# A change to a kernel

A Trainium2 kernel in raw Bass. Each change is traced through the code before it is run; then its result is given, and at the end why.

## The inputs

From the reference program:

~~~python
kernel_name = 'mk_sandwich_d1_jaxref_r4_043234'
_drawn_inputs = setup_inputs
def setup_inputs(seed: int=0):
    np.random.seed(seed)
    _w = jnp.asarray
    def _L0_attn_setup():
        import jax, jax.numpy as jnp
        import numpy as np
        D_MODEL = 256
        N_HEADS = 32
        HEAD_DIM = D_MODEL // N_HEADS
        EPS = 1e-05
        key = jax.random.key(seed)
        ks = jax.random.split(key, 6)
        B, S = (2, 512)
        scale = 1.0 / np.sqrt(D_MODEL)
        return {'x': jax.random.normal(ks[0], (B, S, D_MODEL), dtype=jnp.float32), 'Wqkv_w': jax.random.normal(ks[1], (3 * D_MODEL, D_MODEL), dtype=jnp.float32) * scale, 'Wqkv_b': jax.random.normal(ks[2], (3 * D_MODEL,), dtype=jnp.float32) * 0.01, 'gn_w': jnp.ones((D_MODEL,), dtype=jnp.float32), 'gn_b': jnp.zeros((D_MODEL,), dtype=jnp.float32), 'out_w': jax.random.normal(ks[3], (D_MODEL, D_MODEL), dtype=jnp.float32) * scale, 'out_b': jax.random.normal(ks[4], (D_MODEL,), dtype=jnp.float32) * 0.01}
    _L0_attn_in = _L0_attn_setup()
    def _L0_ffn_setup():
        import jax, jax.numpy as jnp
        import numpy as np
        TOP_K = 2
        def _ffn(x, gw, uw, dw):
            return jax.nn.silu(x @ gw.T) * (x @ uw.T) @ dw.T
        key = jax.random.key(seed)
        ks = jax.random.split(key, 8)
        w = lambda k, shape: jax.random.normal(k, shape, jnp.float32) * 0.02
        return dict(x=jax.random.normal(ks[0], (4, 512, 256), jnp.float32), gate_w=w(ks[1], (8, 256)), expert_gate=w(ks[2], (8, 704, 256)), expert_up=w(ks[3], (8, 704, 256)), expert_down=w(ks[4], (8, 256, 704)), shared_gate=w(ks[5], (704, 256)), shared_up=w(ks[6], (704, 256)), shared_down=w(ks[7], (256, 704)))
    _L0_ffn_in = _L0_ffn_setup()
    _d = {'L0_attn_x': _L0_attn_in['x'], 'L0_attn_Wqkv_w': _L0_attn_in['Wqkv_w'], 'L0_attn_Wqkv_b': _L0_attn_in['Wqkv_b'], 'L0_attn_gn_w': _L0_attn_in['gn_w'], 'L0_attn_gn_b': _L0_attn_in['gn_b'], 'L0_attn_out_w': _L0_attn_in['out_w'], 'L0_attn_out_b': _L0_attn_in['out_b'], 'L0_ffn_gate_w': _L0_ffn_in['gate_w'], 'L0_ffn_expert_gate': _L0_ffn_in['expert_gate'], 'L0_ffn_expert_up': _L0_ffn_in['expert_up'], 'L0_ffn_expert_down': _L0_ffn_in['expert_down'], 'L0_ffn_shared_gate': _L0_ffn_in['shared_gate'], 'L0_ffn_shared_up': _L0_ffn_in['shared_up'], 'L0_ffn_shared_down': _L0_ffn_in['shared_down']}
    _x0 = _d['L0_attn_x']
    _d['L0_attn_x'] = jax.random.normal(jax.random.fold_in(jax.random.key(seed), 1), (8, 512, 256), dtype=_x0.dtype)
    del _x0
    return _d
def setup_inputs(seed=0):
    import zlib
    import numpy as np
    out = dict(_drawn_inputs(seed))
    spreads = {'L0_attn_gn_w': (1.0, 0.2), 'L0_attn_gn_b': (0.0, 0.1)}
    factors = {}
    for name, (base, spread) in spreads.items():
        noise = np.random.default_rng([zlib.crc32(name.encode()), seed]).standard_normal(out[name].shape)
        drawn = base * np.exp(spread * noise) if base else spread * noise
        out[name] = jnp.asarray(drawn.astype(out[name].dtype))
    for name, factor in factors.items():
        out[name] = (out[name] * factor).astype(out[name].dtype)
    return out
~~~

## The kernel

This version passes the check below. Parts that the changes do not touch are left out, as marked.

~~~python
from contextlib import ExitStack
import concourse.bass as bass
from concourse import mybir
F32 = mybir.dt.float32
F16 = mybir.dt.float16
I32 = mybir.dt.int32
BF16 = mybir.dt.bfloat16
ALU = mybir.AluOpType
ACT = mybir.ActivationFunctionType
AX = mybir.AxisListType
P = 128
B, S, D = 8, 512, 256
HD = 8
TOK = B * S
NT = S // P
KD = D // P
E = 8
F = 704
FC = 6
GU = 2 * F
GJ = GU // P
TW = 256
TT = TW // P
NTILE = 2 * TOK // TW + E - 1
NCOL = NTILE * TT
NTB = TOK // P
EPS = 1e-5
X_SCALE = 2.0 ** 11
SLOT_GU = 2 * KD * GU
SLOT_DN = FC * 2 * D
NSLOT = E + 1
NPRE = 7
ORDER = [("ctx",), ("G", 0), ("ctx_out",), ("G", 1), ("channel_stats",), ("H", 0), ("group_mean",), ("G", 2), ("H", 1), ("D", 0),
# ... lines 34 to 40 left out
START = [(-1, "busy", 12), (-1, "ln1_stats"), (-1, "busy", 4), (-1, "ln1_apply"), (-1, "turn1"), (-1, "busy", 14), (-1, "turn1_out"), (-1, "q"), (-1, "q_out"), (-1, "kv", 0),
         (-1, "kv_out", 0), (0, "prep_max", 0), (-1, "kv", 1), (0, "prep_max", 1), (-1, "kv_out", 1), (-1, "kv", 2), (0, "prep_max", 2),
         (-1, "kv_out", 2), (-1, "kv", 3), (0, "prep_diag"), (-1, "kv_out", 3), (-1, "state"), (-1, "state_out"), (0, "ctx"),
         (0, "ctx_out"), (0, "prep_spread"), (0, "channel_stats"), (0, "busy", 9), (0, "ln1_stats"), (0, "group_mean"), (0, "busy", 9), (0, "group_var"),
         (0, "busy", 8), (0, "ln1_apply"), (0, "turn1"), (0, "ctx_norm"), (0, "prep_scale"), (0, "turn1_out"), (0, "prep", 0), (0, "prep", 1), (0, "out"),
         (0, "lno_stats"), (0, "q"), (0, "prep", 2), (0, "lno_apply"), (0, "q_out"), (0, "busy", 10), (0, "kv", 0), (0, "kv_out", 0), (0, "kv", 1),
         (0, "kv_out", 1), (0, "kv", 2), (0, "kv_out", 2), (0, "x2"), (0, "ln2_apply"), (0, "kv", 3), (0, "turn2"), (0, "kv_out", 3),
         (0, "state"), (0, "xhl"), (0, "state_out"), (0, "rows2"), (0, "logits"), (0, "prep", 3), (0, "logits_out")]
PE_FIRST, PE_SECOND = tuple(range(B)), (0, B - 1)
def turned_before(b, by_pe):
    n = sum(c < b for c in by_pe)
    return n, b - n
FIRST_HALF = ("ln1_stats", "ln1_apply", "turn1", "turn1_out", "q", "q_out", "kv", "kv_out", "state", "state_out")
LAST_ORDER = [("ctx",), ("G", 0), ("ctx_out",), ("G", 1), ("channel_stats",), ("H", 0), ("group_mean",), ("H", 1), ("G", 2), ("group_var",),
         ("G", 3), ("H", 2), ("G", 4), ("ctx_norm",), ("H", 3), ("H", 4), ("out",), ("route_probs", 0), ("G", 5), ("lno_stats",),
         ("D", 0), ("G", 6), ("H", 5), ("G", 7), ("D", 1), ("D", 2), ("lno_apply",), ("G", 8), ("route_top1", 0), ("D", 3), ("H", 6),
         ("x2",), ("H", 7), ("D", 4), ("H", 8), ("D", 5), ("ln2_apply",), ("route_top2", 0), ("H", 9), ("D", 6), ("G", 9), ("D", 7),
         ("turn2",), ("G", 10), ("xhl",), ("H", 10), ("rows2",), ("G", 11), ("D", 8), ("logits",), ("D", 9), ("logits_out",), ("D", 10),
         ("H", 11), ("route_probs", 1), ("D", 11)]
TAIL = [("route_top1", 1), ("route_top2", 1), ("G", 0), ("H", 0), ("route_slots",), ("G", 1), ("G", 2), ("H", 1), ("D", 0), ("G", 3),
         ("D", 1), ("route_order",), ("G", 4), ("G", 5), ("H", 2), ("G", 6), ("G", 7), ("route_positions",), ("H", 3), ("route_table",),
         ("H", 4), ("G", 8), ("D", 2), ("one_hots", 0), ("G", 9), ("H", 5), ("H", 6), ("invert", 0), ("one_hots", 1), ("H", 7),
         ("invert", 1), ("D", 3), ("D", 4), ("one_hots", 2), ("invert", 2), ("one_hots", 3), ("H", 8), ("invert", 3), ("one_hots", 4),
         ("invert", 4), ("one_hots", 5), ("D", 5), ("invert", 5), ("G", 10), ("one_hots", 6), ("D", 6), ("H", 9), ("D", 7), ("invert", 6),
         ("one_hots", 7), ("invert", 7), ("G", 11), ("route_indices",), ("H", 10), ("D", 8), ("H", 11), ("D", 9), ("D", 10), ("D", 11)]
LATE = {divmod(17 * (s - NPRE) + at, FC): (kind, s, part)
        for s in range(NPRE, NSLOT)
        for at, kind, part in ((0, "max", 0), (2, "max", 1), (4, "max", 2), (6, "diag", 0), (7, "spread", 0), (8, "scale", 0),
                               (9, "prep", 0), (11, "prep", 1), (13, "prep", 2), (15, "prep", 3))}
GROUP = 4
DONE = [min(GROUP * b + 11, NTILE) for b in range(B)]
CTX, GMEAN, GVAR, OUT, TURN1, QU, TURN2, STATE, LOGIT = 0, 2, 3, 4, 6, 8, 14, 16, 17
KV_USES = [10, 11, 12, 13]
BANK = {CTX: 0, CTX + 1: 1, GMEAN: 2, GVAR: 3, OUT: 0, OUT + 1: 1, TURN1: 2, TURN1 + 1: 3, QU: 2, QU + 1: 3,
        10: 0, 11: 1, 12: 2, 13: 3, TURN2: 0, TURN2 + 1: 1, STATE: 2, LOGIT: 3}
USES_FIRST = [TURN1, TURN1 + 1, QU, QU + 1] + KV_USES + [STATE]
USES_SECOND = [CTX, CTX + 1, GMEAN, GVAR, OUT, OUT + 1, TURN2, TURN2 + 1, LOGIT]
TERMS = [(k, hw, hx) for k in range(KD) for hw, hx in ((0, 0), (0, 1), (1, 0))]
USES = {"ctx": (CTX, CTX + 1), "group_mean": (GMEAN,), "group_var": (GVAR,), "out": (OUT, OUT + 1), "turn1": (TURN1, TURN1 + 1), "q": (QU, QU + 1),
        "turn2": (TURN2, TURN2 + 1), "state": (STATE,), "logits": (LOGIT,)}
PROGRAM = [(step[0], step[1:]) for step in START]
PROGRAM += [(b, step) for b in range(1, B - 1) for step in ORDER if b < NPRE or not step[0].startswith("prep")]
PROGRAM += [(B - 1, step) for step in LAST_ORDER]
BANK_USES = [(b, n) for b, step in PROGRAM if not (step[0] == "turn1" and b + 1 not in PE_FIRST or step[0] == "turn2" and b not in PE_SECOND) for n in ((KV_USES[step[1]],) if step[0] == "kv" else USES.get(step[0], ()))]
def build(nc, x_in, gu_in, dn_in, wqkv_in, wout_in, cols_in, out):
    xf = x_in.rearrange("b s d -> (b s) d")
    of = out.rearrange("b s d -> (b s) d")
    with ExitStack() as ctx:
        def sb(name, cols, dt=F32, parts=P):
            return ctx.enter_context(nc.sbuf_tensor(name, [parts, cols], dt))
        def sem(name):
            return ctx.enter_context(nc.semaphore(name))
        xn2_d = nc.dram_tensor("xn2_d", (TOK, D + E), F32, kind="Internal").ap()
        x2_d = nc.dram_tensor("x2_d", (TOK, D), F32, kind="Internal").ap()
        acc_d = nc.dram_tensor("acc_d", (TOK + TT * P, D), F32, kind="Internal").ap()
        wgu = sb("wgu", NSLOT * SLOT_GU, F16)
        wdn = sb("wdn", NSLOT * SLOT_DN, F16)
        att = sb("att", 5120)
        xres = att[:, 0:1024].rearrange("p (t d) -> p t d", t=NT)
        xn = att[:, 1024:2048].rearrange("p (t d) -> p t d", t=NT)
        kv = att[:, 1024:3072].rearrange("p (t c) -> p t c", t=NT)
# ... lines 102 to 112 left out
        NB = 6
# ... lines 114 to 118 left out
        pick_f = wgu[:, 2 * SLOT_GU:].bitcast(F32)[:, 0:NB * P].rearrange("p (n m) -> p n m", n=NB)
        silu = sb("silu", 2 * TW)
        hf = sb("hf", 2 * TW)
        hT = sb("hT", (FC * 2 - 1) * TW, F16)
        ysb = sb("ysb", TT * D)
        ident = sb("ident", P)
# ... lines 125 to 160 left out
        def rt(n):
            return attw[:, 256 * n:256 * n + 256]
        r_p, r_t, r_o1, r_o2, r_m, r_c, r_s, r_x = (rt(n) for n in range(8))
        PART = ((0, NTB - NT), (NTB - NT, NTB))
        def part_of(a, n, per=E):
            return a[:, PART[n][0] * per:PART[n][1] * per]
        OHB, POOL_H = 4, 1
        OHG = NTB // OHB
        OHR = 4
        oh_lo = [(wdn[:, (E - 1) * SLOT_DN + n * 1024:(E - 1) * SLOT_DN + (n + 1) * 1024] if n < OHR - 1 else attw[:, 2048:2560].bitcast(F16)).rearrange(
            "p (m h c) -> p m h c", m=2, h=OHB) for n in range(OHR)]
        OHI = 2 * OHB * NCOL
        OHS = 5
# ... lines 174 to 187 left out
        ps = [ctx.enter_context(nc.psum_tensor(f"ps{i}", [P, 512], F32)) for i in range(8)]
# ... lines 189 to 252 left out
        hi_made = sem("hi_made")
        lo_made = sem("lo_made")
# ... lines 255 to 294 left out
        def wait(eng, s, value):
            if not (isinstance(value, int) and value <= 0):
                eng.wait_ge(s, value)
        def slot_gu(slot, h, k, j, n=1):
            return wgu[:, bass.ds(slot * SLOT_GU + ((h * KD + k) * GJ + j) * P, n * P)]
        def slot_dn(slot, c, h):
            return wdn[:, bass.ds(slot * SLOT_DN + (h * FC + c) * D, D)]
        def piece_of(slot, h, n):
            if n < KD:
                at = slot * SLOT_GU + (h * KD + n) * GU
                return wgu[:, at:at + GU]
            at = slot * SLOT_DN + (h * FC + (n - KD) * FC // 2) * D
            return wdn[:, at:at + FC // 2 * D]
        def staged(gu, dn, n):
            return gu[:, n * GU:(n + 1) * GU] if n < KD else dn[:, (n - KD) * FC // 2 * D:(n - KD + 1) * FC // 2 * D]
        def scale_of(slot, n, lo=0, hi=P):
            return sc[lo:hi, bass.ds(slot * 4 + n, 1)]
        def x1_ready(eng, b):
            n, m = turned_before(b, PE_FIRST)
            if b in PE_FIRST:
                eng.wait_ge(xq_lo, KD * (n + 1))
            else:
                eng.wait_ge(x1_turned, 16 * NT * (m + 1))
        def x2_count(b):
            n, m = turned_before(b, PE_SECOND)
            return (xhl_made, KD * (n + 1)) if b in PE_SECOND else (x2_turned, 16 * NT * (m + 1))
        def x2_ready(eng, b):
            eng.wait_ge(*x2_count(b))
        def passed(eng):
            eng.sem_inc(wait_passed, 1)
        READ = {LOGIT: (logits_made, 1, 1), STATE: (state_made, 1, 1), GMEAN: (gmean_made, 1, 1), GVAR: (gvar_made, 1, 1)}
# ... lines 326 to 328 left out
        def y_bank(u, tt):
            return y_ps[u][:, tt * D:(tt + 1) * D]
        def att_bank(n):
            return att_ps[BANK[n]]
# ... lines 333 to 345 left out
        def use_done(eng, b, n):
            eng.wait_ge(att_done, BANK_USES.index((b, n)) + 1)
        NG = 4
        block = ctx.enter_context(nc.Block())
        @block.sync
        def _(sp):
            def load_x(b):
                sp.dma_start(xn, xf[bass.ds(b * S, S), :].rearrange("(t p) d -> p t d", p=P)).then_inc(x_loaded, 16)
# ... lines 354 to 357 left out
            def load_stage(s, gu, dn):
                sp.dma_start(gu, gu_in[s]).then_inc(stage_loaded, 16)
                sp.dma_start(dn, dn_in[s]).then_inc(stage_loaded, 16)
            def stage_slot(s):
                sp.wait_ge(prep_lo, s * NG)
                load_stage(s, stg_gu, stg_dn)
            def turn1(b):
                sp.wait_ge(rows1_made, turned_before(b, PE_FIRST)[1] + 1)
                use_done(sp, b - 2, KV_USES[NT - 1])
                for t in range(NT):
                    sp.dma_start_transpose(xq.rearrange("p h k s -> p (h k) s")[:, :, t * P:(t + 1) * P],
                                           rows1[:, t].rearrange("p h d -> p (h d)")).then_inc(x1_turned, 16)
            def turn2(b):
                sp.wait_ge(rows2_made, b + 1)
                if b > 1:
                    sp.wait_ge(gu_done, 2 * FC * (b - 1))
                for t in range(NT):
                    sp.dma_start_transpose(xhl_v[b % 2].rearrange("p h k s -> p (h k) s")[:, :, t * P:(t + 1) * P],
                                           rows2[:, t].rearrange("p h d -> p (h d)")).then_inc(x2_turned, 16)
            def batch(b):
# ... lines 378 to 381 left out
                sp.dma_start(xres, xf[bass.ds(b * S, S), :].rearrange("(t p) d -> p t d", p=P)).then_inc(xres_loaded, 16)
                if b < B - 1 and b + 1 not in PE_FIRST:
                    turn1(b + 1)
                sp.wait_ge(x2_made, b + 1)
                sp.dma_start(x2_d[bass.ds(b * S, S), :].rearrange("(t p) d -> p t d", p=P), xres).then_inc(x2_stored, 16)
                if not isinstance(b, int) or b > 0:
                    store_shared(2 * b - 2)
                if b in PE_SECOND:
# ... lines 390 to 392 left out
                sp.dma_start(xn2_d[bass.ds(b * S, S), 0:D].rearrange("(t p) d -> p t d", p=P),
                             rows2.rearrange("p t h d -> p t (h d)").bitcast(F32)).then_inc(xn2_stored, 16)
                if not isinstance(b, int) or b < B - 1:
                    if not isinstance(b, int) or b < B - 2:
                        use_done(sp, b, STATE)
                        load_x(b + 2)
                    if b < NPRE:
                        stage_slot(b + 1)
                if not isinstance(b, int) or b > 0:
                    store_shared(2 * b - 1)
            def store_shared(t):
                sp.wait_ge(y_made, (t + 3) * TT)
                sp.dma_start(acc_d[bass.ds(t * TW, TW), :].rearrange("(t p) d -> p t d", p=P),
                             ysb[:, :].rearrange("p (t d) -> p t d", t=TT)).then_inc(y_stored, 16)
            load_stage(0, stg_gu, stg_dn)
# ... lines 408 to 424 left out
            def batch_rows(src, n):
                return src[n * S:(n + 1) * S, :].rearrange("(p t) d -> p t d", t=NT)
            def turn_x(i):
                r = i % 2
                sp.wait_ge(xg_loaded[r], 16 * (i + 2 - r))
                sp.wait_ge(gu_done, FC * (2 * B - 2 if i < 2 else 2 * B + i - 1))
                for t in range(TT):
                    sp.dma_start_transpose(xt16[:, r].rearrange("p h k s -> p (h k) s")[:, :, t * P:(t + 1) * P],
                                           xg[:, r, t, 0:D].bitcast(F16)).then_inc(xt_turned[r], 16)
            def load_mid(b):
                if b > 0:
                    sp.wait_ge(out_stored, 16 * b)
                sp.dma_start(x2_mid, batch_rows(x2_d, b)).then_inc(x2_loaded, 16)
                sp.wait_ge(scattered, 16 * TT * DONE[b])
                sp.dma_start(y_mid, batch_rows(acc_d, b)).then_inc(acc_loaded, 16)
            def store_mid(b):
                sp.wait_ge(out_made, b + 1)
                sp.dma_start(batch_rows(of, b), x2_mid).then_inc(out_stored, 16)
            for i in range(NTILE):
# ... lines 444 to 449 left out
                b, n = divmod(i - E - GROUP, GROUP)
                if b > 0 and n == 0:
                    store_mid(b - 1)
                if b >= 0 and n == 1:
                    load_mid(b)
            sp.wait_ge(scattered, 16 * TT * NTILE)
# ... lines 456 to 463 left out
        def _(pool):
# ... lines 465 to 471 left out
            g.iota(iota_i, pattern=[[1, P]], base=0, channel_multiplier=0).then_inc(link_p, 1)
            pool.wait_ge(link_p, 7)
            g.affine_select(out=ident[:, :], in_=ident[:, :], compare_op=ALU.not_equal, fill=1.0, base=0,
                            pattern=[[-1, P]], channel_multiplier=1).then_inc(const_made, 1)
            g.affine_select(out=upper[:, :], in_=upper[:, :], compare_op=ALU.is_gt, fill=0.0, base=0,
                            pattern=[[1, P]], channel_multiplier=-1).then_inc(const_made, 1)
            m3 = mask[:, :].rearrange("p (h c) -> p h c", c=HD)
            g.affine_select(out=m3, in_=m3, compare_op=ALU.is_ge, fill=0.0, base=0,
                            pattern=[[-HD, P // HD], [0, HD]], channel_multiplier=1).then_inc(link_p, 1)
            pool.wait_ge(link_p, 8)
            g.affine_select(out=m3, in_=m3, compare_op=ALU.is_ge, fill=0.0, base=HD - 1,
                            pattern=[[HD, P // HD], [0, HD]], channel_multiplier=-1).then_inc(const_made, 1)
            g.tensor_copy(iota16[:, :], iota_i).then_inc(const_made, 1)
            g.iota(lohi_i[:, 0:NTB], pattern=[[P, NTB]], base=0, channel_multiplier=1).then_inc(link_p, 1)
            g.iota(posi[:, 0:E], pattern=[[-1, E]], base=E, channel_multiplier=0).then_inc(link_p, 1)
            pool.wait_ge(link_p, 10)
            g.tensor_copy(tokf[:, :], lohi_i[:, 0:NTB]).then_inc(const_made, 1)
            g.tensor_copy(rev[:, :], posi[:, 0:E]).then_inc(const_made, 1)
            g.tensor_copy(row_i[:, 0:1], lohi_i[:, 0:1]).then_inc(const_made, 1)
            def root(n, b, cols):
                pool.wait_ge(ve_made[n], b + 1)
                g.tensor_tensor(rstd[n][:, 0:cols], ve[n][:, 0:cols], mhalf[:, 0:cols], ALU.pow).then_inc(rstd_made[n], 1)
            def make_pick():
                g.memset(pick_f, 1.0).then_inc(pick_link, 1)
                pool.wait_ge(pick_link, 1)
                g.affine_select(out=pick_f, in_=pick_f, compare_op=ALU.is_ge, fill=0.0, base=0,
                                pattern=[[-3, NB], [0, P]], channel_multiplier=1).then_inc(pick_link, 1)
                pool.wait_ge(pick_link, 2)
                g.affine_select(out=pick_f, in_=pick_f, compare_op=ALU.is_ge, fill=0.0, base=2,
                                pattern=[[3, NB], [0, P]], channel_multiplier=-1).then_inc(pick_link, 1)
                pool.wait_ge(pick_link, 3)
                g.tensor_copy(bias_blocks, pick_f.rearrange("p n m -> p (n m)")).then_inc(pick_made, 1)
            for b, step in PROGRAM:
                if step[0] == "ln1_stats":
                    if b < 0:
                        make_pick()
                    root(LN1, b + 1, NT)
                if step[0] == "ctx_norm":
                    root(GN, b, KD)
                if step[0] == "lno_stats":
                    root(LNO, b, NT)
                if step[0] == "x2":
                    root(LN2, b, NT)
            for step in TAIL:
                if step[0] == "one_hots":
                    pool.wait_ge(remainders_made, 1)
                    if step[1] == 0:
                        pool.wait_ge(prep_lo, NPRE * NG)
                        x1_ready(pool, B - 1)
                    wait(pool, onehot_used, step[1] - OHR + 1)
                    for h in range(OHB - POOL_H, OHB):
                        j = OHB * step[1] + h
                        for m in range(2):
                            n = m * NTB + j
                            ins = g.tensor_scalar(oh_lo[step[1] % OHR][:, m, h, :], iota16[:, :], lof[:, n:n + 1], tokf[:, j:j + 1], ALU.is_equal, ALU.mult)
                        ins.then_inc(onehot_lo_made, 1)
            pool.wait_ge(idx_made, 2)
            pool.wait_ge(xn2_stored, B * 16)
            pool.wait_ge(comb_stored, 16)
            def gather_x(i, r, first):
                if not first:
                    pool.wait_ge(xt_turned[r], 16 * (i - r))
                    pool.wait_ge(yw_made, i - 1)
                    pool.wait_ge(xg_loaded[r], 16 * (i - r))
                g.tensor_copy(idxc[:, 2 * r:2 * r + 2], idx[:, bass.ds(i * TT, TT)]).then_inc(idxc_made, 1)
                pool.wait_ge(idxc_made, i + 1)
                passed(pool)
                for t in range(TT):
                    g.indirect_dma_start(xg[:, r, t, :], None, xn2_d[:, :],
                                         bass.IndirectOffsetOnAxis(ap=idxc[:, 2 * r + t:2 * r + t + 1], axis=0)).then_inc(xg_loaded[r], 16)
            def scatter(i):
                pool.wait_ge(y_made, (2 * B + i + 3) * TT)
                wait(pool, scattered, 16 * TT * i)
                g.tensor_copy(idxc[:, 4:6], idx_s[:, bass.ds(i * TT, TT)]).then_inc(idxs_made, 1)
                pool.wait_ge(idxs_made, i + 1)
                passed(pool)
                for t in range(TT):
                    g.indirect_dma_start(acc_d, bass.IndirectOffsetOnAxis(ap=idxc[:, 4 + t:5 + t], axis=0), ysb[:, t * D:(t + 1) * D], None,
                                         compute_op=ALU.add).then_inc(scattered, 16)
            def mid_root(b):
                pool.wait_ge(cmb_ve, b + 1)
                g.tensor_tensor(rstd[0][:, :], ve[0][:, :], mhalf[:, :], ALU.pow).then_inc(cmb_rstd, 1)
            gather_x(0, 0, True)
            gather_x(1, 1, True)
            pool.wait_ge(y_stored, 16 * (2 * B + 1))
            pool.wait_ge(spare_rows, 16)
            gather_x(2, 0, False)
            for i in range(E + GROUP):
                gather_x(i + 3, (i + 1) % 2, False)
                scatter(i)
            with pool.Fori(0, B - 2) as b:
                for j in range(GROUP):
                    i = GROUP * b + E + GROUP + j
# ... lines 565 to 572 left out
            for h in range(2):
                pool.wait_ge(cmb_ve, B + h)
                g.tensor_tensor(rstd[1 + h][:, 0:2], ve[1 + h][:, 0:2], mhalf[:, 0:2], ALU.pow).then_inc(cmb_rstd, 1)
        @block.scalar
        def _(act):
# ... lines 578 to 581 left out
            act.wait_ge(wscale_made, 1)
            def weight_hi(lo, hi):
                a.activation(wqkvT[:, 0, :, lo:hi], early[:, :, lo:hi], ACT.Copy, scale=colv[:, 12:13]).then_inc(w_hi_made, 1)
            weight_hi(0, D)
            def gate_up(t, c, slot):
                q = t * FC + c
                act.wait_ge(gu_done, q + 1)
                passed(act)
                if c < FC - 1:
                    a.activation(silu[:, c % 2 * TW:(c % 2 + 1) * TW], gu_ps[c % 2][:, 0:TW], ACT.Silu,
                                 scale=scale_of(slot, 0)).then_inc(silu_made, 1)
                else:
                    a.activation(silu[64:P, TW:2 * TW], gu_ps[1][0:64, 0:TW], ACT.Silu,
                                 scale=scale_of(slot, 0, 0, 64)).then_inc(silu_made, 1)
            def hidden_hi(t, c):
                q = t * FC + c
                act.wait_ge(h_made, q + 3)
                act.wait_ge(dn_done, q + 1)
                h = hf[:, c % 2 * TW:(c % 2 + 1) * TW]
                o = hT[:, c * 2 * TW:c * 2 * TW + TW]
                if c < FC - 1:
                    a.copy(o, h).then_inc(hi_made, 1)
                else:
                    a.copy(o[0:64], h[64:P])
                    a.copy(o[64:P], h[64:P]).then_inc(hi_made, 1)
            def y_out(t, u, slot, routed=None):
                act.wait_ge(dn_done, FC + (t + 1) * FC)
                if routed is None:
                    act.wait_ge(y_stored, 16 * (t + 1))
                else:
                    wait(act, scattered, 16 * TT * routed)
                    act.wait_ge(yw_made, routed + 1)
                passed(act)
                for tt in range(TT):
                    by = scale_of(slot, 2) if routed is None else yw[:, TT * u + tt:TT * u + tt + 1]
                    ins = a.activation(ysb[:, tt * D:(tt + 1) * D], y_bank(u, tt), ACT.Copy, scale=by)
                    ins.then_inc(y_made, 1)
            def ffn_step(kind, n, t0, slot):
                t, c = t0 + n // FC, n % FC
                if kind == "H":
                    gate_up(t, c, slot)
                    if n > 0:
                        hidden_hi(t0 + (n - 1) // FC, (n - 1) % FC)
                    if n == 2 * FC - 1:
                        hidden_hi(t, c)
                elif kind == "D" and c == FC - 1:
                    y_out(t, 0, slot)
            def prep(s, n, gu, dn):
                act.wait_ge(scale_made, s + 1)
                wait(act, prep_lo, s * NG)
                a.activation(piece_of(s, 0, n), staged(gu, dn, n), ACT.Copy, scale=pw[:, 4 + n // KD:5 + n // KD]).then_inc(prep_hi, 1)
            def route_probs(n):
                act.wait_ge(diff_made, n + 1)
                a.activation(part_of(r_p, n), part_of(r_t, n), ACT.Exp).then_inc(exp_made, 1)
            for b, step in PROGRAM:
# ... lines 637 to 639 left out
                if kind == "route_probs":
                    route_probs(step[1])
                if kind == "turn1" and b + 1 not in PE_FIRST:
                    m = turned_before(b + 1, PE_FIRST)[1]
                    act.wait_ge(xn_made, b + 2)
# ... lines 645 to 696 left out
            def lay_out(i, c):
                kind, s, n = LATE.get((i, c), ("", 0, 0)) if isinstance(i, int) else ("", 0, 0)
                if kind == "prep":
                    prep(s, n, *((stg_gu, stg_dn) if s < E else (last_gu, last_dn)))
            def mid(b, n, c):
                if b is not None and n == 2 and c >= 2:
                    if c == 2:
                        act.wait_ge(cmb_nmr, b + 1)
                        passed(act)
                    row = y_mid[:, c - 2, :]
                    ins = a.activation(row, row, ACT.Identity, bias=cmb_shift[0][:, c - 2:c - 1], scale=rstd[0][:, c - 2:c - 1])
                    if c == FC - 1:
                        ins.then_inc(cmb_norm, 1)
# ... lines 710 to 724 left out
            def expert_of(i):
                return act.value_load(eid[0:1, bass.ds(i, 1)], min_val=1, max_val=E)
# ... lines 727 to 746 left out
        def _(pe):
# ... lines 748 to 750 left out
            def gate_up(t, c, slot, x, x_sem, x_count):
                q = t * FC + c
                if c == 0:
                    pe.wait_ge(x_sem, x_count)
                pe.wait_ge(h_made, q + 1)
                halves = ((c, 0), (5 + c, TW)) if c < FC - 1 else ((GJ - 1, 0),)
                for j, at in halves:
                    o = gu_ps[c % 2][:, at:at + TW]
                    for n, (k, hw, hx) in enumerate(TERMS):
                        ins = te.matmul(o, slot_gu(slot, hw, k, j), x(hx, k), start=(n == 0), stop=(n == len(TERMS) - 1))
                ins.then_inc(gu_done, 1)
            def down(t, u, c, slot, tiles_out=2):
                q = t * FC + c
                if c == 0:
                    pe.wait_ge(y_made, (t + tiles_out) * TT)
                pe.wait_ge(lo_made, q + 3)
                for tt in range(TT):
                    def h(hl):
                        at = (c * 2 + hl) * TW + tt * P
                        return hT[:, at:at + P]
# ... lines 771 to 774 left out
                ins.then_inc(dn_done, 1)
            def ffn_step(kind, n, t0, b):
                t, c = t0 + n // FC, n % FC
                if kind == "G":
                    u = n // FC
                    if t == 0 and c == 0:
                        pe.wait_ge(prep_lo, NG)
                    gate_up(t, c, 0, lambda h, k: xhl_v[t // 2 % 2][:, h, k, u * TW:(u + 1) * TW], *x2_count(t // 2))
                elif kind == "D":
                    down(t, 0, c, 0)
            def spread(s):
                pe.wait_ge(diag_made, s + 2)
                wait(pe, max_read, s + 1)
                te.matmul(max_ps[:, 0:2 * P], ones16[:, :], diag[:, :], start=True, stop=True).then_inc(max_spread, 1)
            def turn(b, n, rows, made, count):
                pe.wait_ge(made, count)
                for k in range(KD):
                    bank_ready(pe, b, n + k)
                    for t in range(NT):
                        ins = te.transpose(att_bank(n + k)[:, t * P:(t + 1) * P], rows[:, t, k * P:(k + 1) * P], ident[:, :])
                    ins.then_inc(att_done, 1)
            def keep_busy(n):
                cols = ones16[:, :].rearrange("p (o m) -> p o m", o=1).to_broadcast([P, 4, P])
                for _ in range(n):
                    te.matmul(gu_ps[1][:, :].rearrange("p (o m) -> p o m", o=4), ones16[:, :], cols, start=True, stop=True)
# ... lines 800 to 900 left out
            def routed(i, r, slot, before, later=None):
                t = 2 * B + i
                def gu(c):
                    kind, s, n = LATE.get((i, c), ("", 0, 0)) if isinstance(i, int) else ("", 0, 0)
                    if c == 0 and isinstance(i, int) and i < E:
                        pe.wait_ge(prep_lo, NG * (max(i + 1, NPRE - 1) + 1))
                    gate_up(t, c, slot, lambda h, k: xt16[:, r, h, k, :], xt_turned[r], 16 * (i + 2 - r))
                    if kind == "spread":
                        spread(s)
                gu(0)
                if before is not None:
                    down(t - 1, 1 - r, 3, before)
                gu(1)
                if before is not None:
                    down(t - 1, 1 - r, 4, before)
                gu(2)
                if before is not None:
                    down(t - 1, 1 - r, 5, before)
                after = later() if later else None
                gu(3)
                down(t, r, 0, slot, 2 if isinstance(i, int) and i == 0 else 1)
                gu(4)
                down(t, r, 1, slot)
# ... lines 924 to 926 left out
            def expert_of(i):
                return pe.value_load(eid[0:1, bass.ds(i, 1)], min_val=1, max_val=E)
# ... lines 929 to 951 left out
        def _(dve):
            v = nc.vector
            dve.sem_inc(h_made, 2)
            dve.sem_inc(lo_made, 2)
            def weight_max():
                dve.wait_ge(wqkv_staged, 16)
                v.tensor_reduce(mx[:, 0:1], early, AX.XY, ALU.max, apply_absolute_value=True).then_inc(setup_link, 1)
                dve.wait_ge(gate_loaded, 16)
                v.tensor_reduce(mx[:, 1:2], gateT, AX.X, ALU.max, apply_absolute_value=True).then_inc(setup_link, 1)
                dve.wait_ge(const_made, 7)
                dve.wait_ge(setup_link, 2)
                v.tensor_scalar(diag[:, 0:P], ident[:, :], mx[:, 0:1], None, ALU.mult)
                v.tensor_scalar(diag[:, P:2 * P], ident[:, :], mx[:, 1:2], None, ALU.mult).then_inc(diag_made, 1)
# ... lines 965 to 979 left out
            def split_bias():
                def bl(ins):
                    ins.then_inc(bias_link, 1)
                    bias_links[0] += 1
                    dve.wait_ge(bias_link, bias_links[0])
# ... lines 985 to 988 left out
                for n in range(3):
                    bl(v.tensor_copy(bias16, bias_rest))
                    ins = v.tensor_copy(parts[:, :, n], bias16)
                    if n < 2:
                        bl(ins)
                        bl(v.tensor_tensor(bias_rest, bias_rest, parts[:, :, n], ALU.subtract))
                    else:
                        ins.then_inc(bias_split, 1)
            def spread_bias():
                dve.wait_ge(pick_made, 1)
                dve.wait_ge(bias_turned, 1)
                blocks = bias_blocks[0:3 * NB].rearrange("p (n m) -> p n m", n=NB)
                rows = max_ps[0:3 * NB, 2 * P:3 * P].rearrange("p (o m) -> p o m", o=1).to_broadcast([3 * NB, NB, P])
                v.tensor_tensor(blocks, rows, blocks, ALU.mult).then_inc(bias_made, 1)
            def weight_lo(n, lo, hi):
                dve.wait_ge(w_hi_made, n + 1)
                v.scalar_tensor_tensor(out=wqkvT[:, 1, :, lo:hi], in0=early[:, :, lo:hi], scalar=colv[:, 12:13], in1=wqkvT[:, 0, :, lo:hi],
                                       op0=ALU.mult, op1=ALU.subtract).then_inc(w_lo_made, 1)
            def gate_halves():
                v.tensor_scalar(gate16[:, 0:KD * E], gateT, colv[:, 14:15], None, ALU.mult).then_inc(gate_made, 1)
                dve.wait_ge(gate_made, 1)
                v.scalar_tensor_tensor(out=gate16[:, KD * E:], in0=gateT, scalar=colv[:, 14:15], in1=gate16[:, 0:KD * E],
                                       op0=ALU.mult, op1=ALU.subtract).then_inc(gate_made, 1)
                dve.wait_ge(setup_loaded, 16)
            links = [0]
            def linked(ins):
                ins.then_inc(link_v, 1)
                links[0] += 1
                dve.wait_ge(link_v, links[0])
            def stats(src, b, n):
                for t in range(NT):
                    ins = v.bn_stats(st6[n][:, 6 * t:6 * t + 6], src(t))
                linked(ins)
                for t in range(NT):
                    ins = v.bn_aggr(mv[n][:, 2 * t:2 * t + 2], st6[n][:, 6 * t:6 * t + 6])
                linked(ins)
                v.tensor_scalar(ve[n][:, :], mv[n].rearrange("p (t s) -> p t s", s=2)[:, :, 1], EPS, None, ALU.add).then_inc(ve_made[n], 1)
            def normalise(rows, n):
                for t in range(NT):
                    ins = v.tensor_scalar(rows[:, t, :], rows[:, t, :], mv[n][:, 2 * t:2 * t + 1], rstd[n][:, t:t + 1], ALU.subtract, ALU.mult)
                return ins
            def gate_up(t, c, slot):
                q = t * FC + c
                dve.wait_ge(silu_made, q + 1)
                dve.wait_ge(lo_made, q + 1)
                lo = 0 if c < FC - 1 else 64
                up = gu_ps[c % 2][:, TW:2 * TW] if c < FC - 1 else gu_ps[1][64:P, 0:TW]
                v.scalar_tensor_tensor(out=hf[lo:P, c % 2 * TW:(c % 2 + 1) * TW], in0=up, scalar=scale_of(slot, 1, lo, P),
                                       in1=silu[lo:P, c % 2 * TW:(c % 2 + 1) * TW], op0=ALU.mult, op1=ALU.mult).then_inc(h_made, 1)
            def hidden_lo(t, c):
                q = t * FC + c
                dve.wait_ge(hi_made, q + 1)
                h = hf[:, c % 2 * TW:(c % 2 + 1) * TW]
                hi = hT[:, c * 2 * TW:c * 2 * TW + TW]
                if c < FC - 1:
                    lo = hT[:, c * 2 * TW + TW:(c + 1) * 2 * TW]
                    v.tensor_tensor(lo, h, hi, ALU.subtract).then_inc(lo_made, 1)
                else:
                    v.tensor_tensor(hi[64:P], h[64:P], hi[64:P], ALU.subtract).then_inc(lo_made, 1)
            def ffn_step(kind, n, t0, slot):
                if kind == "H":
                    gate_up(t0 + n // FC, n % FC, slot)
                    if n > 0:
                        hidden_lo(t0 + (n - 1) // FC, (n - 1) % FC)
                    if n == 2 * FC - 1:
                        hidden_lo(t0 + n // FC, n % FC)
            def prep_max(s, n, gu, dn):
                if s < E:
                    dve.wait_ge(stage_loaded, 32 * (s + 1))
                else:
                    dve.wait_ge(last_loaded, 32)
                part = staged(gu, dn, n) if n < KD else dn
                v.tensor_reduce(mx[:, n:n + 1], part, AX.X, ALU.max, apply_absolute_value=True).then_inc(mx_made, 1)
            def prep_diag(s):
                dve.wait_ge(mx_made, 3 * s + 3)
                dve.wait_ge(max_spread, s + 1)
                v.tensor_scalar(diag[:, 0:P], ident[:, :], mx[:, 0:1], None, ALU.mult).then_inc(diag_half, 1)
                v.tensor_scalar(diag[:, P:2 * P], ident[:, :], mx[:, 2:3], None, ALU.mult)
                dve.wait_ge(diag_half, s + 1)
                v.scalar_tensor_tensor(out=diag[:, 0:P], in0=ident[:, :], scalar=mx[:, 1:2], in1=diag[:, 0:P], op0=ALU.mult, op1=ALU.max).then_inc(diag_made, 1)
            def prep_scale(s, l2):
                dve.wait_ge(max_spread, s + 2)
# ... lines 1071 to 1081 left out
            def prep(s, n, gu, dn):
                dve.wait_ge(prep_hi, s * NG + n + 1)
                v.scalar_tensor_tensor(out=piece_of(s, 1, n), in0=staged(gu, dn, n), scalar=pw[:, 4 + n // KD:5 + n // KD], in1=piece_of(s, 0, n),
                                       op0=ALU.mult, op1=ALU.subtract).then_inc(prep_lo, 1)
            rlinks = [0]
            def rl(ins):
                ins.then_inc(rt_link, 1)
                rlinks[0] += 1
                dve.wait_ge(rt_link, rlinks[0])
            def te8(a):
                return a.rearrange("p (t e) -> p t e", e=E)
            def by_tile(a):
                return a.rearrange("p (t o) -> p t o", o=1).to_broadcast([P, a.shape[-1], E])
            ends, base_, start = (small[:, 128 + 8 * n:136 + 8 * n] for n in range(3))
            one8 = small[:, 184:192]
            def route(kind, n):
# ... lines 1098 to 1102 left out
                def first_of(dst, top):
                    rl(v.tensor_reduce(top, te8(pr), AX.X, ALU.max))
                    rl(v.tensor_tensor(te8(xx), te8(pr), by_tile(top), ALU.is_equal))
                    rl(v.tensor_tensor(te8(xx), te8(xx), rev_b, ALU.mult))
                    rl(v.tensor_reduce(mr, te8(xx), AX.X, ALU.max))
                    rl(v.tensor_tensor(te8(dst), rev_b, by_tile(mr), ALU.is_equal))
                if kind == "route_probs":
                    dve.wait_ge(logits_made, B - 1 + n)
                    rl(v.tensor_reduce(ms, te8(lg), AX.X, ALU.max))
                    v.tensor_tensor(te8(df), te8(lg), by_tile(ms), ALU.subtract).then_inc(diff_made, 1)
                if kind == "route_top1":
                    dve.wait_ge(exp_made, n + 1)
# ... lines 1115 to 1135 left out
            for b, step in PROGRAM:
# ... lines 1137 to 1144 left out
                if kind == "ln1_apply":
                    dve.wait_ge(rstd_made[LN1], b + 2)
                    normalise(xn, LN1).then_inc(xn_made, 1)
                    if b < 0:
                        weight_scale()
                        weight_lo(0, 0, D)
                if kind == "turn1" and b + 1 not in PE_FIRST:
                    dve.wait_ge(rows1_hi, turned_before(b + 1, PE_FIRST)[1] + 1)
                    v.scalar_tensor_tensor(out=rows1[:, :, 1, :], in0=xn, scalar=X_SCALE, in1=rows1[:, :, 0, :], op0=ALU.mult, op1=ALU.subtract).then_inc(rows1_made, 1)
                if kind == "turn1_out" and b + 1 in PE_FIRST:
                    for k in range(KD):
                        dve.wait_ge(xq_hi, KD * turned_before(b + 1, PE_FIRST)[0] + k + 1)
                        v.scalar_tensor_tensor(out=xq[:, 1, k, :], in0=att_bank(TURN1 + k)[:, :], scalar=X_SCALE, in1=xq[:, 0, k, :],
                                               op0=ALU.mult, op1=ALU.subtract).then_inc(xq_lo, 1)
                    if b < 0:
                        weight_lo(1, D, 3 * D)
# ... lines 1161 to 1168 left out
                if kind == "prep_max":
                    prep_max(b, step[1], stg_gu, stg_dn)
                    if b == 0 and step[1] == 0:
                        spread_bias()
                        gate_halves()
# ... lines 1174 to 1207 left out
                    def out_row(t):
                        if t % 2 == 0:
                            use_done(dve, b, OUT + t // 2)
                        return att_bank(OUT + t // 2)[:, t % 2 * D:(t % 2 + 1) * D]
# ... lines 1212 to 1226 left out
                if kind == "xhl" and b in PE_SECOND:
                    for k in range(KD):
                        dve.wait_ge(hi_x_made, KD * turned_before(b, PE_SECOND)[0] + k + 1)
                        v.scalar_tensor_tensor(out=xhl_v[b % 2][:, 1, k, :], in0=att_bank(TURN2 + k)[:, :], scalar=X_SCALE, in1=xhl_v[b % 2][:, 0, k, :],
                                               op0=ALU.mult, op1=ALU.subtract).then_inc(xhl_made, 1)
                if kind == "rows2":
                    dve.wait_ge(rows2_hi, b + 1)
                    v.scalar_tensor_tensor(out=rows2[:, :, 1, :], in0=xres, scalar=X_SCALE, in1=rows2[:, :, 0, :], op0=ALU.mult, op1=ALU.subtract).then_inc(rows2_made, 1)
            for step in TAIL:
                kind = step[0]
# ... lines 1237 to 1326 left out
            def ll(ins):
                ins.then_inc(late_link, 1)
                late_links[0] += 1
                dve.wait_ge(late_link, late_links[0])
            def lay_out(i, c):
                kind, s, n = LATE.get((i, c), ("", 0, 0)) if isinstance(i, int) else ("", 0, 0)
                stage = (stg_gu, stg_dn) if s < E else (last_gu, last_dn)
                if kind == "max":
                    prep_max(s, n, *stage)
                if kind == "diag":
                    prep_diag(s)
                if kind == "scale":
                    prep_scale(s, ll)
                if kind == "prep":
                    prep(s, n, *stage)
            def ml(ins, b, n):
                ins.then_inc(mid_link, 1)
                dve.wait_ge(mid_link, 2 * b + n)
                passed(dve)
            def row_stats(rows, at, lo, hi):
                for t in range(lo, hi):
                    ins = v.bn_stats(st6[at][:, 6 * t:6 * t + 6], rows[:, t, :])
                return ins
            def row_means(at, n):
                for t in range(n):
                    ins = v.bn_aggr(mv[at][:, 2 * t:2 * t + 2], st6[at][:, 6 * t:6 * t + 6])
                return ins
            def row_var(at, n):
                v.tensor_scalar(ve[at][:, 0:n], mv[at].rearrange("p (t s) -> p t s", s=2)[:, 0:n, 1], EPS, None, ALU.add).then_inc(cmb_ve, 1)
            def row_shift(at, n):
                v.scalar_tensor_tensor(out=cmb_shift[at][:, 0:n], in0=mv[at].rearrange("p (t s) -> p t s", s=2)[:, 0:n, 0], scalar=-1.0,
                                       in1=rstd[at][:, 0:n], op0=ALU.mult, op1=ALU.mult).then_inc(cmb_nmr, 1)
# ... lines 1359 to 1399 left out
            def expert_of(i):
                return dve.value_load(eid[0:1, bass.ds(i, 1)], min_val=1, max_val=E)
# ... lines 1402 to 1415 left out
            def el(ins):
                ins.then_inc(end_link, 1)
                end_links[0] += 1
                dve.wait_ge(end_link, end_links[0])
# ... lines 1420 to 1434 left out
    def f32(name):
        return _np.asarray(inputs[name])
    def gate_up(g, u):
        g, u = (w.T.reshape(KD, P, F) for w in (g, u))
        n5 = 5 * P
        w = _np.concatenate([g[:, :, :n5], u[:, :, :n5], g[:, :, n5:], u[:, :, n5:]], axis=2)
        return w.transpose(1, 0, 2).reshape(P, KD * GU)
    def down(d):
        w = d.T
        w = _np.concatenate([w, w[5 * P:]], axis=0)
        return w.reshape(FC, P, D).transpose(1, 0, 2).reshape(P, FC * D)
    def by_partition(w):
        return w.T.reshape(KD, P, -1).transpose(1, 0, 2).reshape(P, -1)
# ... lines 1448 to 1460 left out
def kernel(**inputs):
# ... lines 1462 to 1466 left out
    for name, a in _laid_out(inputs).items():
        a = _np.ascontiguousarray(a)
        arrays[f"in_{name}"] = a
        args.append(nc.dram_tensor(f"in_{name}", a.shape, mybir.dt.from_np(a.dtype), kind="ExternalInput").ap())
    args.append(nc.dram_tensor("out_x", (B, S, D), F32, kind="ExternalOutput").ap())
# ... lines 1472 to 1475 left out
~~~

## The check

Each version is built for the chip and then run in the instruction-level simulator with its race detector on. The run must end, and the outputs must be finite and agree with the reference within bounds. A version can fail by a data race, a semaphore race, a deadlock, NaN or inf, wrong values, a read of memory that it has not written, or a refusal by the build. The simulator fills memory that was never written with NaN and refuses most reads of bytes that still belong to an earlier tile.

## Change 1, to the kernel above

~~~diff
--- before.py
+++ after.py
@@ -68,6 +68,7 @@
         for at, kind, part in ((0, "max", 0), (2, "max", 1), (4, "max", 2), (6, "diag", 0), (7, "spread", 0), (8, "scale", 0),
                                (9, "prep", 0), (11, "prep", 1), (13, "prep", 2), (15, "prep", 3))}
 GROUP = 4
+POOL_LO = (2 * B - 4, 2 * B - 3)
 DONE = [min(GROUP * b + 11, NTILE) for b in range(B)]
 CTX, GMEAN, GVAR, OUT, TURN1, QU, TURN2, STATE, LOGIT = 0, 2, 3, 4, 6, 8, 14, 16, 17
 KV_USES = [10, 11, 12, 13]
@@ -501,7 +502,27 @@
                                 pattern=[[3, NB], [0, P]], channel_multiplier=-1).then_inc(pick_link, 1)
                 pool.wait_ge(pick_link, 3)
                 g.tensor_copy(bias_blocks, pick_f.rearrange("p n m -> p (n m)")).then_inc(pick_made, 1)
+            def hidden_lo(t, c):
+                q = t * FC + c
+                if t not in POOL_LO:
+                    return
+                pool.wait_ge(hi_made, q + 1)
+                pool.wait_ge(lo_made, q + 2)
+                h = hf[:, c % 2 * TW:(c % 2 + 1) * TW]
+                hi = hT[:, c * 2 * TW:c * 2 * TW + TW]
+                if c < FC - 1:
+                    lo = hT[:, c * 2 * TW + TW:(c + 1) * 2 * TW]
+                    g.tensor_tensor(lo, h, hi, ALU.subtract).then_inc(lo_made, 1)
+                else:
+                    g.tensor_tensor(hi[64:P], h[64:P], hi[64:P], ALU.subtract).then_inc(lo_made, 1)
+                    pool.wait_ge(lo_made, q + 3)
             for b, step in PROGRAM:
+                if step[0] == "H":
+                    t0, n = 2 * b - 2, step[1]
+                    if n > 0:
+                        hidden_lo(t0 + (n - 1) // FC, (n - 1) % FC)
+                    if n == 2 * FC - 1:
+                        hidden_lo(t0 + n // FC, n % FC)
                 if step[0] == "ln1_stats":
                     if b < 0:
                         make_pick()
@@ -1037,6 +1058,8 @@
                                        in1=silu[lo:P, c % 2 * TW:(c % 2 + 1) * TW], op0=ALU.mult, op1=ALU.mult).then_inc(h_made, 1)
             def hidden_lo(t, c):
                 q = t * FC + c
+                if isinstance(t, int) and t in POOL_LO:
+                    return
                 dve.wait_ge(hi_made, q + 1)
                 h = hf[:, c % 2 * TW:(c % 2 + 1) * TW]
                 hi = hT[:, c * 2 * TW:c * 2 * TW + TW]
~~~

### Trace

1. The diff, hunk by hunk.
- Module level: `POOL_LO = (2 * B - 4, 2 * B - 3)`, which is (12, 13) for B = 8.
- Pool block: a new `hidden_lo` waits on `hi_made` and `lo_made`, reads `hf` and `hT` hi, writes `hT` lo (or `hi[64:P]`), and increments `lo_made`. It is called from "H" steps of PROGRAM.
- DVE block: `hidden_lo` returns at once for t in (12, 13). This removes a wait on `hi_made`, a subtract and an increment.

2. Which steps are affected? Pool uses `t0 = 2 * b - 2`. START has no "H" step. Batch 1 gives tiles 0 and 1, and batch 6 gives 10 and 11, so all of these return early. Batch 7 gives 12 and 13, in LAST_ORDER. TAIL tiles are 14 and 15 if the same numbering continues (`FC * (2 * B - 2 ...)` in `turn_x` agrees). Pool therefore performs q = 72..83: for n = 1..11 it performs index n-1, and for n = 11 also index 11. That is twelve subtracts, and DVE skips the same twelve through the same `n > 0` and `n == 2 * FC - 1` rules. None is lost or doubled.

3. Does `lo_made` keep its values? `dve.sem_inc(lo_made, 2)` makes the count q+3 after unit q.
- First trip: DVE's q = 71 brings 74. Pool's q = 72 waits `q + 2` = 74, then brings 75.
- Middle: q = 77 (c = 5) waits 79, brings 80 and waits 80. q = 78 waits 80 and brings 81.
- Last: q = 83 waits 85 and brings 86.

Handback: DVE's q = 84 subtract runs at n = 1 of tiles 14/15, after `gate_up` for q = 85, whose `dve.wait_ge(lo_made, q + 1)` is 86. Only Pool's last increment can bring 86, so DVE's increment to 87 is ordered behind it. Each transfer between incrementing engines is ordered by a wait on the previous full count. The semaphore-race suspicion closes on those two waits.

4. Are Pool's operands complete when read? ACT waits `h_made, q + 3`, which is DVE's write of `hf` for q, before its copies. It then increments `hi_made` on the last copy, and Pool waits `hi_made, q + 1`. For c = 5, the first copy `o[0:64]` has no increment, but the Trainium skill's PSUM page states that the ScalarE queue is strict FIFO. Pool also touches only `hi[64:P]`, written by the second copy, which carries the increment. Pool's inputs are written.

5. Can DVE overwrite `hf` while Pool reads it? `gate_up` for q+2 uses the same half because FC is even and parity continues across tiles. It waits `lo_made >= q + 3`, which is Pool's completion of q. Example: q = 74 waits 75, brought by q = 72. At the handback, q = 84 waits 85 (q = 82 done) and q = 85 waits 86 (q = 83 done). This closes, ACT's read of the same half included, since Pool passed `hi_made` first.

6. What about `hT`? From `y_out`'s `dn_done` target FC + (t+1)·FC, the count starts at FC. ACT's `dn_done, q + 1` therefore means that down of q-6 finished. PE's down waits `lo_made, q + 3`, so ACT's next write to a block follows both Pool's access and PE's read. For ACT q = 84, down of 78 is done, and it waited for 81, Pool's count. Pool's own lo write overwrites what PE read for q-6, and that passes through ACT's `dn_done` wait and `hi_made`. DVE's later lo write for q = 84 follows `hi_made` 85 and `lo_made` 86. For c = 5, ACT q = 89 waits for down of 83, which waited for 86. No pair is left open.

7. Did the removed DVE wait on `hi_made` order something else? After H n, DVE formerly knew ACT's hidden_hi(n-1) and, behind it, down of n-7. It still waits `silu_made, q + 1`. ACT's silu for n follows PE's G n and everything ACT issued earlier. In LAST_ORDER, D0 precedes G7, D1..D3 precede G8, and D4 precedes G9 and G11, while D5 precedes G11, so G n is behind the down steps that the old wait implied. The Trainium skill's TensorE page says matmuls complete in program order. What DVE no longer knows at once is the last one or two hi copies, whose buffers steps 5 and 6 cover. The other loss is the completion of DVE's own `gate_up(n-1)`: `hf` is next rewritten behind `lo_made`. `bank_ready` and `route` are partly left out; nothing printed there depends on `hi_made`.

8. Can Pool's new position deadlock? Pool in H n needs ACT's H n, which needs PE's G n, DVE's H n-1 and down of n-7. DVE's H n needs Pool's unit n-2, performed in H n-1.
- Roots: Pool does GN at `ctx_norm`, after H2. H2 needs G2 and DVE's H1, both listed before `group_var`. LNO comes at `lno_stats` after H4, and LN2 at `x2` after H6. The printed `ln1_apply` waits its root one step later than the stats, and the H units ahead of each root do not need that root's result.
- PE: D9 needs unit 9 from H10, listed earlier. D10 is listed before H11 but needs unit 10, which Pool makes in H11. Is that a cycle? PE's G11 stands before D8, so `gu_done` for H11 is already issued. ACT's hidden_hi(10) and (11) need only D4 and D5. Pool proceeds, so D10 is released.
- `pool.wait_ge(lo_made, q + 3)` at c = 5 waits for Pool's own increment just issued.

No cycle appears. TAIL's Pool waits come after H11 and do not feed it.

9. Is the instruction legal on Pool? All operands are SBUF tensors: `hf` F32, `hT` F16. No PSUM operand is present. Slices start at partition 0 or 64, both inputs alike. Elementwise arithmetic on this engine runs in fp32 by the Trainium skill's GPSIMD page, and the F16 output is a conversion, not an accumulation. That page also warns that consecutive Pool instructions do not synchronise the cores. Each core here reads and writes its own partitions, and `lo_made, q + 2` waits for the previous unit anyway. Whether mixed F32/F16 inputs are special on Pool, the Trainium skill does not say; the ISA operation is otherwise the one DVE used. The in-place c = 5 form has identical input and output patterns.

10. Counts of `passed`: DVE's `hidden_lo` never called it, and Pool's does not either. `wait_passed` totals are unchanged. The names `hf`, `hT`, `g` and `FC` are in scope in Pool's block.

11. Weighing. No fault is met on the printed lines. The riskiest new access is Pool's read of `hf` beside DVE's next `gate_up`, closed by `dve.wait_ge(lo_made, q + 1)`. Next is the handback of `lo_made` at q = 84, closed by the same wait at 86. Values should equal the former ones. Residual doubt lies in the omitted lines and in Pool's mixed-dtype subtract. The forecast is a pass.

Verdict before the run: it passes the check (chance of passing: 88 in 100).

### Result

The version passed the check. It also gave the right result on a Trainium2 chip.

## Why change 1 passed

A near version failed with a data race:

~~~text
RaceCondition: Serialization hazard (Pool instruction with Q7 core 0 reading SBUF partitions 64-79 then Pool instruction with Q7 core 4 reading SBUF partitions 64-79): the earlier instruction is Pool instruction #63 and engine Pool is only synchronized with Pool instructions through #62 when the current instruction issues; two Q7 cores both reading, or both writing, the same 16 SBUF partitions at the same time can corrupt data and hang the Pool engine (seen on trn2 hardware). Make the Pool engine wait for the earlier instruction's completion before it issues the current one.
Earlier instruction:
[cut]
~~~

From that version to this one:

~~~diff
--- before.py
+++ after.py
@@ -516,4 +516,5 @@
                 else:
                     g.tensor_tensor(hi[64:P], h[64:P], hi[64:P], ALU.subtract).then_inc(lo_made, 1)
+                    pool.wait_ge(lo_made, q + 3)
             for b, step in PROGRAM:
                 if step[0] == "H":
~~~

The fragile place is Pool's c = 5 subtract, `g.tensor_tensor(hi[64:P], h[64:P], hi[64:P], ALU.subtract)`. Its operands start at partition 64, so Q7 core 0 serves partitions 64-79. In a Pool instruction starting at partition 0, core 4 serves them. Core order alone cannot separate the two.

After q = 77, done in H 6, LAST_ORDER has `("x2",)`, where Pool runs `root(LN2, b, NT)`. That root waits only for `ve_made` and reads `ve` and `mhalf` from partition 0. The next subtract would wait for `lo_made` 80, but the root comes first. The line `pool.wait_ge(lo_made, q + 3)` waits for exactly 80, the full completion of q = 77, before the root issues.

The near version lacks that line. Its message shows core 0, then core 4, reading partitions 64-79, with Pool synchronized only through #62 when #63 is the earlier instruction. The later instruction is cut from the message; the root is the likely one.

The opposite change of start, into q = 77, is covered. `pool.wait_ge(lo_made, q + 2)` waits for 79, so q = 76 is done on all cores, and the LNO root stands before it.

The deciding rule comes from the message, with cores counted from the operand's start. The GPSIMD page supports it: Pool order is no barrier between cores.

The trace in hindsight. The forecast was right, but the deciding hazard was not closed. Steps 3, 5 and 6 soundly close the counts and buffers.

Step 9 is false: "Each core here reads and writes its own partitions". At start 64, core 0 serves 64-79, which core 4 serves at start 0. Its "waits for the previous unit anyway" does not cover the root after q = 77. Step 8 saw the added wait only as a deadlock question.

Step 7 is false: "D1..D3 precede G8". Only D1 and D2 do; D3 follows G8.

Step 8 is false: `ln1_apply` "one step later"; START puts `("busy", 4)` between in the first case.

The pass settles the mixed F32/F16 subtract for this run. `bank_ready` and the left-out parts of `route` stayed unseen.

To carry over. When work moved to Pool starts at a partition other than 0, map the Q7 cores from that start and check that a wait for its completion or an explicit drain on Pool stands before the next Pool instruction with another start in which a different Q7 core reads, or writes, the same 16 SBUF partitions that the work reads, or writes, including unrelated ones such as `root`.
